# A change to a kernel

A Trainium2 kernel in raw Bass. Each change is traced through the code before it is run; then its result is given, and at the end why.

## The inputs

From the reference program:

~~~python
kernel_name = 'mk_seq_postln_d1_jaxref_r8_3d1f8f'
~~~

The reference program's inputs, by name, type and shape:

~~~text
L0_attn_x: float32 [16, 256, 128]
L0_attn_u_w: float32 [128, 384]
L0_attn_u_b: float32 [384]
L0_attn_v_w: float32 [128, 384]
L0_attn_v_b: float32 [384]
L0_attn_o_w: float32 [384, 128]
L0_attn_o_b: float32 [128]
L0_attn_pos_w: float32 [1, 64]
L0_attn_pos_b: float32 [64]
L0_attn_lw0: float32 [64, 64]
L0_attn_lb0: float32 [64]
L0_attn_lw1: float32 [64, 64]
L0_attn_lb1: float32 [64]
L0_attn_lw2: float32 [64, 64]
L0_attn_lb2: float32 [64]
L0_attn_out_w: float32 [64, 384]
L0_attn_out_b: float32 [384]
L0_ffn_slot_query: float32 [1, 16, 128]
L0_ffn_d_Wq: float32 [128, 128]
L0_ffn_d_Wk: float32 [128, 128]
L0_ffn_d_Wv: float32 [128, 128]
L0_ffn_d_Wo: float32 [128, 128]
L0_ffn_d_bq: float32 [128]
L0_ffn_d_bk: float32 [128]
L0_ffn_d_bv: float32 [128]
L0_ffn_d_bo: float32 [128]
L0_ffn_c_Wq: float32 [128, 128]
L0_ffn_c_Wk: float32 [128, 128]
L0_ffn_c_Wv: float32 [128, 128]
L0_ffn_c_Wo: float32 [128, 128]
L0_ffn_c_bq: float32 [128]
L0_ffn_c_bk: float32 [128]
L0_ffn_c_bv: float32 [128]
L0_ffn_c_bo: float32 [128]
L0_ffn_e_ln_g: float32 [16, 128]
L0_ffn_e_ln_b: float32 [16, 128]
L0_ffn_e_W1: float32 [16, 128, 512]
L0_ffn_e_b1: float32 [16, 512]
L0_ffn_e_Wg: float32 [16, 128, 512]
L0_ffn_e_bg: float32 [16, 512]
L0_ffn_e_W2: float32 [16, 512, 128]
L0_ffn_e_b2: float32 [16, 128]
~~~

## The kernel

This version passes the check below. Parts that the changes do not touch are left out, as marked.

~~~python
from contextlib import ExitStack
import numpy as np
import concourse.bass as bass
from concourse import mybir
F32 = mybir.dt.float32
BF16 = mybir.dt.bfloat16
ALU = mybir.AluOpType
ACT = mybir.ActivationFunctionType
AX = mybir.AxisListType
P = 128
B = 16
N = 256
D = 128
CH = 384
NC = CH // P
R = 64
NF = 256
NQ = NF // P
H = 16
DH = D // H
S = 16
HS = H * S
FF = 512
NFC = FF // P
ROW = 32
EG = P // ROW
GROUPS = H // EG
LN_EPS = 1e-5
RMS_EPS = 1e-8
SCALE = float(1.0 / np.sqrt(DH))
SHARED = 10752
PAIRS = B // 2
W_MAIN = {"u_w": CH, "o_w": NC * D, "u_b": NC}
W_SLOT = {"d_Wq": D, "d_WkT": D, "d_Wv": D, "d_Wo": D, "c_Wq": D, "c_Wk": D, "c_Wv": D, "c_Wo": D,
          "slotT": S, "d_bq": 1, "d_bk": 1, "d_bv": 1, "d_bo": 1, "c_bq": 1, "c_bk": 1, "c_bv": 1,
          "ln_gT": S, "ln_bT": S, "b2T": S}
W_CONST = {"ident": P, "mean": P, "headmask": HS, "diagmask": 2 * D, "pick": S}
W_POS = {"pos_w": R, "pos_b": R, "index": 2, "decay": 2, "part": 3}
ROW_V, ROW_O, ROW_C = 0, CH, CH + D
ROWS = CH + 2 * D
def columns(widths):
    at, out = 0, {}
    for name, width in widths.items():
        out[name] = slice(at, at + width)
        at += width
    return out, at
def later(j, p, k):
    return j + (p + k) // 2, (p + k) % 2
def build(nc, xT, x, v_w, w_main, w_slot, w_const, w_pos, w_lin, rows, dft_t, dft_f, dft_i, experts, bias_1, bias_g, out):
# ... lines 50 to 54 left out
    with ctx:
        def sb(name, shape, dt=F32):
            return ctx.enter_context(nc.sbuf_tensor(name, shape, dt))
        def sem(name):
            return ctx.enter_context(nc.semaphore(name))
        shared = sb("shared", [P, SHARED])
        top = [0]
        def phase():
            top[0] = 0
        def part_of(shape):
            n = int(np.prod(shape))
            v = shared[:, top[0]:top[0] + n]
            top[0] += n
            assert top[0] <= SHARED
            if len(shape) == 1:
                return v
            names = "abcd"[:len(shape)]
            return v.rearrange(f"p ({' '.join(names)}) -> p {' '.join(names)}",
                               **dict(zip(names[1:], shape[1:])))
# ... lines 74 to 79 left out
        dft_f_sb = sb("dft_f_sb", [P, 2, NF])
        dft_i_sb = sb("dft_i_sb", [P, NQ, 2, P])
        exp_sb = sb("exp_sb", [P, H, 3 * FF])
        def main(name):
            return main_sb[:, main_at[name]]
        def slot(name):
            return slot_sb[:, slot_at[name]]
        def const(name):
            return const_sb[:, const_at[name]]
        def pos(name):
            return pos_sb[:, pos_at[name]]
        ident = const("ident")
# ... lines 92 to 102 left out
        A_r = sb("A_r", [P, NQ, CH])
        A_i = sb("A_i", [P, NQ, CH])
        phase()
        xT_sb = sb("xT_sb", [P, 2, N])
        x_sb = sb("x_sb", [P, 2, N])
        v_sb = part_of([2, CH])
        vs_sb = part_of([2, CH])
        vd_sb = part_of([2, CH])
        u_sb = part_of([2, NC, N])
        rr = part_of([NQ, CH])
        ii = part_of([NQ, CH])
        ri = part_of([NQ, CH])
        ir = part_of([NQ, CH])
        Y_r = part_of([NQ, CH])
        Y_i = part_of([NQ, CH])
        odd_sb = part_of([NC, P])
        y_sb = part_of([NC, 2, P])
        g_sb = part_of([NC, 2, P])
        res_sb = sb("res_sb", [P, 2, D])
# ... lines 122 to 124 left out
        x1_sb = sb("x1_sb", [P, 2, 2, D])
        x1T_sb = sb("x1T_sb", [P, 2, N])
        v2_sb = sb("v2_sb", [P, 2, 2, D])
# ... lines 128 to 139 left out
        x1T_all = sb("x1T_all", [P, B, N])
        x1_out = nc.dram_tensor("x1_scratch", (B, P, N), F32, kind="Internal").ap()
        v2_out = nc.dram_tensor("v2_scratch", (B, P, N), F32, kind="Internal").ap()
# ... lines 143 to 148 left out
        dc = sb("dc", [P, 2])
        dcs = sb("dcs", [P, 2])
        dmax = sb("dmax", [P, 2, 2])
        dmc = sb("dmc", [P, 2, 2])
        dnb = sb("dnb", [P, 2, 2])
        dP = part_of([2, 2, N])
        dsum = sb("dsum", [P, 2, 2])
        drec = sb("drec", [P, 2, 2])
# ... lines 157 to 197 left out
        bank = [ctx.enter_context(nc.psum_tensor(f"bank{i}", [P, 512], F32)) for i in range(8)]
# ... lines 199 to 205 left out
        st_x1 = [sem("st_x10"), sem("st_x11")]
        st_x1T = [sem("st_x1T0"), sem("st_x1T1")]
        st_v2 = [sem("st_v20"), sem("st_v21")]
# ... lines 209 to 214 left out
        s_seen = sem("s_seen")
        s_ve, c_ve, e_ve, e_rstd = sem("s_ve"), sem("c_ve"), sem("e_ve"), sem("e_rstd")
        s_dq, s_dqb, s_dA, s_prep, s_pchain2 = sem("s_dq"), sem("s_dqb"), sem("s_dA"), sem("s_prep"), sem("s_pchain2")
        s_vps, s_v, s_sd = sem("s_vps"), sem("s_v"), sem("s_sd")
        s_fwd, s_prod, s_Y = sem("s_fwd"), sem("s_prod"), sem("s_Y")
        s_ups, s_u, s_inv, s_odd, s_y, s_g = (sem("s_ups"), sem("s_u"), sem("s_inv"), sem("s_odd"), sem("s_y"),
                                              sem("s_g"))
        s_ops, s_res, s_bn, s_mv, s_rstd, s_x1 = (sem("s_ops"), sem("s_res"), sem("s_bn"), sem("s_mv"),
                                                  sem("s_rstd"), sem("s_x1"))
        s_xtps, s_x1T, s_v2ps, s_v2 = sem("s_xtps"), sem("s_x1T"), sem("s_v2ps"), sem("s_v2")
        d_sps, d_max, d_mc, d_nb, d_p, d_tps, d_pT = (sem("d_sps"), sem("d_max"), sem("d_mc"), sem("d_nb"),
                                                      sem("d_p"), sem("d_tps"), sem("d_pT"))
        d_rec, d_zps, d_z, d_ops, d_o = sem("d_rec"), sem("d_zps"), sem("d_z"), sem("d_ops"), sem("d_o")
# ... lines 228 to 235 left out
        def wait(eng, semaphore, n):
            if isinstance(n, int) and n <= 0:
                return
            eng.wait_ge(semaphore, n)
        def steps(eng, step, before, after, first, last):
            def one(t):
                step(t // 2, t % 2, lambda k: 0 <= t + k < B)
            lo = before // 2
            hi = (B - after) // 2
            for t in range(first, 2 * lo):
                one(t)
            with eng.Fori(lo, hi) as j:
                step(j, 0, lambda k: True)
                step(j, 1, lambda k: True)
            for t in range(2 * hi, last):
                one(t)
        block = ctx.enter_context(nc.Block())
        @block.sync
        def _(sp):
# ... lines 255 to 266 left out
            def step(j, p, has):
                t = 2 * j + p
                ja, pa = later(j, p, -2)
                jb, pb = later(j, p, -1)
                if has(0):
                    wait(sp, l_exp[p], 16 * j)
                    sp.dma_start(exp_sb[:, bass.ds(t, 1), :].rearrange("p a f -> p (a f)"),
                                 experts[bass.ds(t, 1), :, :].rearrange("a p f -> p (a f)")).then_inc(l_exp[p], 16)
                if has(0):
                    wait(sp, s_res, t - 1)
                    sp.dma_start(x_sb[:, p, :], x[bass.ds(t, 1), :, :].rearrange("a p n -> p (a n)")
                                 ).then_inc(l_x[p], 16)
                if has(-2):
                    sp.wait_ge(s_v2, t - 1)
                    sp.dma_start(v2_out[bass.ds(2 * ja + pa, 1), :, :].rearrange("a p n -> p (a n)"),
                                 v2_sb[:, pa, :, :].rearrange("p h d -> p (h d)")).then_inc(st_v2[pa], 16)
                if has(2):
                    sp.wait_ge(s_ups, t + 1)
                    sp.dma_start(xT_sb[:, p, :], xT[bass.ds(t + 2, 1), :, :].rearrange("a p n -> p (a n)")
                                 ).then_inc(l_xT[p], 16)
                if has(-1):
                    sp.wait_ge(s_x1, t)
                    sp.dma_start(x1_out[bass.ds(2 * jb + pb, 1), :, :].rearrange("a p n -> p (a n)"),
                                 x1_sb[:, pb, :, :].rearrange("p h d -> p (h d)")).then_inc(st_x1[pb], 16)
                    sp.wait_ge(s_x1T, t)
                    sp.dma_start(x1T_all[:, bass.ds(2 * jb + pb, 1), :].rearrange("p a n -> p (a n)"),
                                 x1T_sb[:, pb, :]).then_inc(st_x1T[pb], 16)
            steps(sp, step, 4, 2, 0, B + 2)
            for p in range(2):
                sp.wait_ge(st_v2[p], 16 * PAIRS)
                sp.wait_ge(st_x1[p], 16 * PAIRS)
            sp.dma_start(eb1, bias_1).then_inc(l_bias[0], 16)
            sp.dma_start(ebg, bias_g).then_inc(l_bias[1], 16)
            def values(j, p, has):
                t = 2 * j + p
                wait(sp, d_zps, t - 1)
                sp.dma_start(v2_in[:, p, :], v2_out[bass.ds(t, 1), :, :].rearrange("a p n -> p (a n)")
                             ).then_inc(l_v2[p], 16)
            steps(sp, values, 4, 0, 0, B)
            def residuals(j, p, has):
                t = 2 * j + p
                if has(0):
                    wait(sp, c_res, t - 1)
                    sp.dma_start(x1_in[:, p, :], x1_out[bass.ds(t, 1), :, :].rearrange("a p n -> p (a n)")
                                 ).then_inc(l_x1[p], 16)
                if has(-2):
                    ja, pa = later(j, p, -2)
                    sp.wait_ge(c_y, t - 1)
                    sp.dma_start(out[bass.ds(2 * ja + pa, 1), :, :].rearrange("a p n -> p (a n)"),
                                 y_out[:, pa, :, :].rearrange("p h d -> p (h d)")).then_inc(st_out[pa], 16)
# ... lines 317 to 319 left out
        @block.tensor
        def _(pe):
            mm = nc.tensor.matmul
            def project_v(j, p):
                for h in range(2):
                    mm(bank[h][:, 0:CH], xT_sb[:, p, h * P:(h + 1) * P], vw_sb[:, :], start=True, stop=False)
                    mm(bank[h][:, 0:CH], ones_bf[:, :], row_parts[:, ROW_V:ROW_V + CH],
                       start=False, stop=True).then_inc(s_vps, 1)
            pe.wait_ge(l_const, 16)
            pe.wait_ge(l_lin, 16)
            for layer in range(4):
# ... lines 331 to 333 left out
                if layer == 0:
                    pe.wait_ge(l_xT[0], 16)
                    pe.wait_ge(l_vw, 16)
                    pe.wait_ge(s_rows, 1)
                    pe.wait_ge(s_ones, 1)
                    project_v(0, 0)
                if layer == 1:
                    pe.wait_ge(l_slot, 16)
                    mm(bank[4][:, 0:S], slot("d_Wq"), slot("slotT"), start=True, stop=True).then_inc(s_dq, 1)
                if layer == 2:
                    pe.wait_ge(s_dqb, 1)
# ... lines 345 to 364 left out
            def step(j, p, has):
                t = 2 * j + p
                if has(0):
                    pe.wait_ge(s_sd, t + 1)
                    if isinstance(t, int) and t == 0:
                        pe.wait_ge(s_A, 4)
                        pe.wait_ge(l_f, 16)
                    else:
                        pe.wait_ge(s_prod, 4 * t)
                    for q in range(NQ):
                        mm(bank[4 + q][:, 0:CH], dft_f_sb[:, 0, q * P:(q + 1) * P], vs_sb[:, p, :],
                           start=True, stop=True)
                    for q in range(NQ):
                        final = mm(bank[6 + q][:, 0:CH], dft_f_sb[:, 1, q * P:(q + 1) * P], vd_sb[:, p, :],
                                   start=True, stop=True)
                    final.then_inc(s_fwd, 1)
                if has(-2):
                    _, pa = later(j, p, -2)
                    pe.wait_ge(s_x1T, t - 1)
                    for h in range(2):
                        final = mm(bank[1][:, 256 + h * D:256 + (h + 1) * D], x1T_sb[:, pa, h * P:(h + 1) * P],
                                   slot("d_Wv"), start=True, stop=True)
                    final.then_inc(s_v2ps, 1)
                if has(1):
                    jn, pn = later(j, p, 1)
                    pe.wait_ge(l_xT[pn], 16 * (jn + 1))
                    pe.wait_ge(s_v, 2 * t + 2)
                    wait(pe, s_res, t - 1)
                    wait(pe, s_v2, t - 1)
                    project_v(jn, pn)
                if has(0):
                    if isinstance(t, int) and t == 0:
                        pe.wait_ge(l_main, 16)
                    wait(pe, s_y, 2 * t)
                    for c in range(NC):
                        o = bank[2 + c // 2][:, (c % 2) * N:(c % 2 + 1) * N]
                        mm(o, main("u_w")[:, c * P:(c + 1) * P], xT_sb[:, p, :], start=True,
                           stop=True).then_inc(s_ups, 1) if c == NC - 1 else \
                            mm(o, main("u_w")[:, c * P:(c + 1) * P], xT_sb[:, p, :], start=True, stop=True)
                if has(-1):
                    pe.wait_ge(s_g, t)
                    if has(1):
                        pe.wait_ge(s_v, 2 * t + 4)
                    wait(pe, s_res, t - 1)
                    for h in range(2):
                        o = bank[0][:, h * D:(h + 1) * D]
                        for c in range(NC):
                            mm(o, g_sb[:, c, h, :], main("o_w")[:, c * D:(c + 1) * D], start=(c == 0), stop=False)
                        final = mm(o, ones_bf[:, :], row_parts[:, ROW_O:ROW_O + D], start=False, stop=True)
                    final.then_inc(s_ops, 1)
                if has(0):
                    if isinstance(t, int) and t == 0:
                        pe.wait_ge(l_i, 16)
                    pe.wait_ge(s_u, t + 1)
# ... lines 419 to 424 left out
                    for c in range(NC):
                        for q in range(NQ):
                            final = mm(bank[3][:, c * P:(c + 1) * P], Y_i[:, q, c * P:(c + 1) * P],
                                       dft_i_sb[:, q, 1, :], start=(q == 0), stop=(q == NQ - 1))
                    final.then_inc(s_inv, 1)
                if has(-1):
                    _, pb = later(j, p, -1)
                    pe.wait_ge(s_x1, t)
                    wait(pe, s_v2, t - 1)
                    for h in range(2):
                        final = nc.tensor.transpose(bank[1][:, h * P:(h + 1) * P], x1_sb[:, pb, h, :], ident)
                    final.then_inc(s_xtps, 1)
            steps(pe, step, 4, 2, 0, B + 2)
            def scores(j, p):
                t = 2 * j + p
                wait(pe, d_p, 2 * (t - 1))
                for c in range(2):
                    final = mm(bank[p][:, c * N:(c + 1) * N], dA[:, c * P:(c + 1) * P],
                               x1T_all[:, bass.ds(t, 1), :].rearrange("p a n -> p (a n)"), start=True, stop=True)
                final.then_inc(d_sps, 1)
            for p in range(2):
                pe.wait_ge(st_x1T[p], 16 * PAIRS)
            pe.wait_ge(s_res, B)
            pe.wait_ge(s_v2, B)
            scores(0, 0)
            def dispatch(j, p, has):
                t = 2 * j + p
                if has(1):
                    scores(*later(j, p, 1))
                if has(0):
                    pe.wait_ge(d_p, 2 * t + 2)
                    wait(pe, d_pT, t - 1)
                    for h in range(2):
                        for c in range(2):
                            final = nc.tensor.transpose(bank[2 + p][:, h * HS + c * P:h * HS + (c + 1) * P],
                                                        dP[:, p, c, h * P:(h + 1) * P], ident)
                    final.then_inc(d_tps, 1)
                if has(-1):
                    jb, pb = later(j, p, -1)
                    pe.wait_ge(d_pT, t)
                    pe.wait_ge(l_v2[pb], 16 * (jb + 1))
                    wait(pe, d_z, 2 * (t - 2))
                    for c in range(2):
                        for h in range(2):
                            final = mm(bank[4 + pb][:, c * D:(c + 1) * D], dPT[:, pb, h, c * P:(c + 1) * P],
                                       v2_in[:, pb, h * D:(h + 1) * D],
                                       start=(h == 0), stop=(h == 1))
                    final.then_inc(d_zps, 1)
                if has(-2):
                    _, pa = later(j, p, -2)
                    pe.wait_ge(d_z, 2 * (t - 1))
                    wait(pe, d_o, t - 3)
                    for c in range(2):
                        final = mm(bank[6 + pa][:, 0:S], dZ[:, pa, c, :], const("pick"), start=(c == 0), stop=(c == 1))
                    final.then_inc(d_ops, 1)
# ... lines 480 to 498 left out
            def up(g):
                wait(pe, e_in, 2 * (g - 1))
                for k, w0 in ((2, 0), (4, FF)):
                    for e in range(EG):
                        final = mm(bank[k + g % 2][e * ROW:(e + 1) * ROW, :], eh[:, g * EG + e, :],
                                   exp_sb[:, g * EG + e, w0:w0 + FF], start=True, stop=True)
                    final.then_inc(e_up, 1)
            def flip(g):
                pe.wait_ge(e_ug, g + 1)
                wait(pe, e_ugT, g - 1)
                for f in range(NFC):
                    final = nc.tensor.transpose(bank[6 + g % 2][:, f * P:(f + 1) * P], eug[:, g % 2, f * P:(f + 1) * P],
                                                ident)
                final.then_inc(e_tr, 1)
            def down(g):
                pe.wait_ge(e_ugT, g + 1)
                for f in range(NFC):
                    for e in range(EG):
                        w0 = 2 * FF + f * P
                        final = mm(bank[0][e * ROW:(e + 1) * ROW, g * D:(g + 1) * D],
                                   eugT[:, g % 2, f * P + e * ROW:f * P + (e + 1) * ROW],
                                   exp_sb[:, g * EG + e, w0:w0 + P], start=(f == 0), stop=(f == NFC - 1))
                final.then_inc(e_y, 1)
# ... lines 522 to 537 left out
            def queries(j, p):
                t = 2 * j + p
                wait(pe, c_q, t)
                mm(bank[0][:, 0:N], slot("c_Wq"), x1T_all[:, bass.ds(t, 1), :].rearrange("p a n -> p (a n)"),
                   start=True, stop=True).then_inc(c_qps, 1)
# ... lines 543 to 583 left out
        def _(act):
            def silu_v():
                pass
            def v_of(j, p):
                t = 2 * j + p
                for h in range(2):
                    act.wait_ge(s_vps, 2 * t + h + 1)
                    if h == 0:
                        wait(act, s_sd, t)
                    nc.scalar.activation(v_sb[:, h, :], bank[h][:, 0:CH], ACT.Silu).then_inc(s_v, 1)
            v_of(0, 0)
            def step(j, p, has):
                t = 2 * j + p
                if has(-2):
                    ja, pa = later(j, p, -2)
                    act.wait_ge(s_v2ps, t - 1)
                    wait(act, st_v2[pa], 16 * ja)
                    nc.scalar.activation(v2_sb[:, pa, :, :].rearrange("p h d -> p (h d)"), bank[1][:, 256:512],
                                         ACT.Copy).then_inc(s_v2, 1)
                if has(1):
                    v_of(*later(j, p, 1))
                if has(0):
                    act.wait_ge(s_ups, t + 1)
                    wait(act, s_g, t - 1)
                    for c in range(NC):
                        final = nc.scalar.activation(u_sb[:, p, c, :],
                                                     bank[2 + c // 2][:, (c % 2) * N:(c % 2 + 1) * N],
                                                     ACT.Silu, bias=main("u_b")[:, c:c + 1])
                    final.then_inc(s_u, 1)
                    act.wait_ge(s_inv, t + 1)
                    wait(act, s_y, 2 * t)
                    nc.scalar.activation(odd_sb[:, :, :].rearrange("p c n -> p (c n)"), bank[3][:, 0:CH],
                                         ACT.Copy).then_inc(s_odd, 1)
                if has(-1):
                    jb, pb = later(j, p, -1)
                    act.wait_ge(s_xtps, t)
                    wait(act, st_x1T[pb], 16 * jb)
                    nc.scalar.activation(x1T_sb[:, pb, :], bank[1][:, 0:N], ACT.Copy).then_inc(s_x1T, 1)
            steps(act, step, 4, 2, 0, B + 2)
            def dispatch(j, p, has):
                t = 2 * j + p
                if has(0):
                    act.wait_ge(d_nb, t + 1)
                    wait(act, d_tps, t - 1)
                    wait(act, d_rec, t - 1)
                    for c in range(2):
                        nc.scalar.activation(dP[:, p, c, :], bank[p][:, c * N:(c + 1) * N], ACT.Exp,
                                             bias=dnb[:, p, c:c + 1], scale=SCALE,
                                             accum_out=dsum[:, p, c:c + 1]).then_inc(d_p, 1)
                    act.wait_ge(d_tps, t + 1)
                    wait(act, d_zps, t - 1)
                    nc.scalar.activation(dPT[:, p, :, :].rearrange("p h s -> p (h s)"), bank[2 + p][:, :],
                                         ACT.Copy).then_inc(d_pT, 1)
            steps(act, dispatch, 4, 0, 0, B)
            def silus(g):
                for k, buf in ((0, eu_in), (1, eg_in)):
                    act.wait_ge(e_in, 2 * g + k + 1)
                    nc.scalar.activation(buf[:, g % 2, :], buf[:, g % 2, :], ACT.Silu).then_inc(e_act, 1)
            for g in range(GROUPS + 1):
# ... lines 643 to 649 left out
            def q_out(j, p):
                t = 2 * j + p
                act.wait_ge(c_qps, t + 1)
                wait(act, c_sps, t - 1)
                nc.scalar.activation(cqT[:, p, :], bank[0][:, 0:N], ACT.Identity, bias=slot("c_bq")).then_inc(c_q, 1)
# ... lines 655 to 678 left out
        def _(pool):
# ... lines 680 to 686 left out
            for layer in range(4):
                pool.wait_ge(s_pms, layer + 1)
                tt(prms[:, 1, :], prms[:, 0, :], plus_half[:, :], ALU.pow).then_inc(s_prms, 1)
            def sums(j, p):
                t = 2 * j + p
                pool.wait_ge(s_v, 2 * t + 2)
                wait(pool, s_fwd, t - 1)
                tt(vs_sb[:, p, :], v_sb[:, 0, :], v_sb[:, 1, :], ALU.add)
                tt(vd_sb[:, p, :], v_sb[:, 0, :], v_sb[:, 1, :], ALU.subtract).then_inc(s_sd, 1)
            sums(0, 0)
            def step(j, p, has):
                t = 2 * j + p
                if has(-1):
                    _, pb = later(j, p, -1)
                    pool.wait_ge(s_y, 2 * t)
                    pool.wait_ge(s_u, t)
                    wait(pool, s_ops, t - 1)
                    tt(g_sb[:, :, :, :].rearrange("p c h n -> p c (h n)"),
                       y_sb[:, :, :, :].rearrange("p c h n -> p c (h n)"), u_sb[:, pb, :, :],
                       ALU.mult).then_inc(s_g, 1)
                if has(0):
                    wait(pool, s_inv, t)
                    pool.wait_ge(s_prod, 4 * t + 2)
                    tt(Y_r[:, :, :], rr[:, :, :], ii[:, :, :], ALU.subtract).then_inc(s_Y, 1)
                    pool.wait_ge(s_prod, 4 * t + 4)
                    tt(Y_i[:, :, :], ri[:, :, :], ir[:, :, :], ALU.add).then_inc(s_Y, 1)
                if has(-1):
                    pool.wait_ge(s_ve, t)
                    tt(rstd_sb[:, :], ve_sb[:, :], minus_half[:, :], ALU.pow).then_inc(s_rstd, 1)
                if has(1):
                    sums(*later(j, p, 1))
            steps(pool, step, 4, 2, 0, B + 1)
            pool.wait_ge(e_ve, 1)
            tt(erstd[:, :], eve[:, :], minus_half[:, :], ALU.pow).then_inc(e_rstd, 1)
            mask = const("headmask").rearrange("p (h s) -> p h s", h=H)
            pool.wait_ge(e_chain, 13)
            def blocks(j, p):
                t = 2 * j + p
                wait(pool, c_sps, t - 1)
                tt(kb[:, p, :, :], ckT[:, bass.ds(t, 1), :].to_broadcast([P, H, S]), mask, ALU.mult).then_inc(c_blk, 1)
                wait(pool, c_vops, t - 1)
                tt(vb[:, p, :, :], cvT[:, bass.ds(t, 1), :].to_broadcast([P, H, S]), mask, ALU.mult).then_inc(c_blk, 1)
            blocks(0, 0)
            def combine(j, p, has):
                t = 2 * j + p
                if has(1):
                    blocks(*later(j, p, 1))
                if has(-2):
                    pool.wait_ge(c_ve, t - 1)
                    tt(rstd_sb[:, :], ve_sb[:, :], minus_half[:, :], ALU.pow).then_inc(c_rstd, 1)
                if has(0):
                    pool.wait_ge(c_rec, t + 1)
                    wait(pool, c_tps, t - 1)
                    tt(cp[:, p, :, :].rearrange("p h (g s) -> p (h g) s", s=S), ce[:, p, :, :],
                       crec[:, p, :].unsqueeze(2).to_broadcast([P, 2 * H, S]), ALU.mult).then_inc(c_p, 1)
            steps(pool, combine, 4, 2, 0, B + 2)
        @block.vector
        def _(dve):
# ... lines 745 to 769 left out
            def link(ins):
                chain[0] += 1
                ins.then_inc(s_pchain, 1)
                dve.wait_ge(s_pchain, chain[0])
# ... lines 774 to 817 left out
            def statistics(src, n, s_src, s_stats, s_mean, s_eps):
                dve.wait_ge(s_src, n + 1)
                for h in range(2):
                    last = nc.vector.bn_stats(st_sb[:, h, :], src[:, h, :])
                last.then_inc(s_stats, 1)
                dve.wait_ge(s_stats, n + 1)
                dve.sem_inc(s_seen, 1)
                for h in range(2):
                    last = nc.vector.bn_aggr(mv_sb[:, h, :], st_sb[:, h, :])
                last.then_inc(s_mean, 1)
                dve.wait_ge(s_mean, n + 1)
                ts(ve_sb[:, :], mv_sb[:, :, 1], LN_EPS, None, ALU.add).then_inc(s_eps, 1)
            def normalise(src, dst, n, s_inverse, s_dst):
                dve.wait_ge(s_inverse, n + 1)
                for h in range(2):
                    last = ts(dst[:, h, :], src[:, h, :], mv_sb[:, h, 0:1], rstd_sb[:, h:h + 1], ALU.subtract,
                              ALU.mult)
                last.then_inc(s_dst, 1)
            def step(j, p, has):
                t = 2 * j + p
                if has(0):
                    dve.wait_ge(s_fwd, t + 1)
                    wait(dve, s_Y, 2 * t)
                    for q in range(NQ):
                        last = tt(rr[:, q, :], bank[4 + q][:, 0:CH], A_r[:, q, :], ALU.mult)
                    last.then_inc(s_prod, 1)
                    for q in range(NQ):
                        last = tt(ii[:, q, :], bank[6 + q][:, 0:CH], A_i[:, q, :], ALU.mult)
                    last.then_inc(s_prod, 1)
                    for q in range(NQ):
                        last = tt(ri[:, q, :], bank[6 + q][:, 0:CH], A_r[:, q, :], ALU.mult)
                    last.then_inc(s_prod, 1)
                    for q in range(NQ):
                        last = tt(ir[:, q, :], bank[4 + q][:, 0:CH], A_i[:, q, :], ALU.mult)
                    last.then_inc(s_prod, 1)
                if has(-1):
                    jb, pb = later(j, p, -1)
                    dve.wait_ge(l_x[pb], 16 * (jb + 1))
                    wait(dve, s_x1, t - 1)
                    dve.wait_ge(s_ops, t)
                    tt(res_sb[:, :, :].rearrange("p h d -> p (h d)"), bank[0][:, 0:2 * D],
                       x_sb[:, pb, :], ALU.add).then_inc(s_res, 1)
                    wait(dve, st_x1[pb], 16 * jb)
                    wait(dve, s_xtps, t - 2)
                    statistics(res_sb, t - 1, s_res, s_bn, s_mv, s_ve)
                    normalise(res_sb, x1_sb[:, pb, :, :], t - 1, s_rstd, s_x1)
                if has(0):
                    dve.wait_ge(s_odd, t + 1)
                    wait(dve, s_g, t)
                    even = bank[2][:, 0:CH].rearrange("p (c n) -> p c n", c=NC)
                    tt(y_sb[:, :, 0, :], even, odd_sb[:, :, :], ALU.add).then_inc(s_y, 1)
                    tt(y_sb[:, :, 1, :], even, odd_sb[:, :, :], ALU.subtract).then_inc(s_y, 1)
            steps(dve, step, 4, 2, 0, B + 1)
            def dispatch(j, p, has):
                t = 2 * j + p
                if has(0):
                    dve.wait_ge(d_sps, t + 1)
                    nc.vector.tensor_reduce(dmax[:, p, :], bank[p][:, :].rearrange("p (c n) -> p c n", c=2), AX.X,
                                            ALU.max).then_inc(d_max, 1)
                    dve.wait_ge(d_max, t + 1)
                    tt(dmc[:, p, :], dmax[:, p, :], dc[:, :], ALU.add).then_inc(d_mc, 1)
                    dve.wait_ge(d_mc, t + 1)
                    stt(dnb[:, p, :], dmc[:, p, :], -SCALE, dcs[:, :], ALU.mult, ALU.add).then_inc(d_nb, 1)
                if has(-1):
                    _, pb = later(j, p, -1)
                    dve.wait_ge(d_p, 2 * t)
                    nc.vector.reciprocal(drec[:, pb, :], dsum[:, pb, :]).then_inc(d_rec, 1)
                    dve.wait_ge(d_rec, t)
                    dve.wait_ge(d_zps, t)
                    wait(dve, d_ops, t - 2)
                    for c in range(2):
                        stt(dZ[:, pb, c, :], bank[4 + pb][:, c * D:(c + 1) * D], drec[:, pb, c:c + 1],
                            const("diagmask")[:, c * D:(c + 1) * D], ALU.mult, ALU.mult).then_inc(d_z, 1)
                if has(-2):
                    ja, pa = later(j, p, -2)
                    dve.wait_ge(d_ops, t - 1)
                    ts(dOT[:, bass.ds(2 * ja + pa, 1), :].rearrange("p a s -> p (a s)"), bank[6 + pa][:, 0:S],
                       slot("d_bv"), None, ALU.add).then_inc(d_o, 1)
            steps(dve, dispatch, 4, 2, 0, B + 2)
            def bcast(ap):
                return ap.unsqueeze(2).to_broadcast([P, ap.shape[1], B])
            en = [0]
            def elink(ins):
                en[0] += 1
                ins.then_inc(e_chain, 1)
                dve.wait_ge(e_chain, en[0])
            def grid(ap):
                return ap.rearrange("p (s b) -> p s b", b=B)
# ... lines 906 to 921 left out
            def biased(g):
                for k, buf, bias in ((2, eu_in, eb1), (4, eg_in, ebg)):
                    dve.wait_ge(e_up, 2 * g + k // 2)
                    wait(dve, e_ug, g - 1)
                    tt(buf[:, g % 2, :], bank[k + g % 2][:, :], bias[:, g, :], ALU.add).then_inc(e_in, 1)
            def products(g):
                dve.wait_ge(e_act, 2 * g + 2)
                wait(dve, e_tr, g - 1)
                tt(eug[:, g % 2, :], eu_in[:, g % 2, :], eg_in[:, g % 2, :], ALU.mult).then_inc(e_ug, 1)
# ... lines 931 to 994 left out
def kernel(**inputs):
# ... lines 996 to 1029 left out
    args = [nc.dram_tensor(k, v.shape, F32, kind="ExternalInput").ap() for k, v in arrays.items()]
    args.append(nc.dram_tensor("out", (B, P, N), F32, kind="ExternalOutput").ap())
# ... lines 1032 to 1036 left out
~~~

## The check

Each version is built for the chip and then run in the instruction-level simulator with its race detector on. The run must end, and the outputs must be finite and agree with the reference within bounds. A version can fail by a data race, a semaphore race, a deadlock, NaN or inf, wrong values, a read of memory that it has not written, or a refusal by the build. The simulator fills memory that was never written with NaN and refuses most reads of bytes that still belong to an earlier tile.

## Change 1, to the kernel above

~~~diff
--- before.py
+++ after.py
@@ -215,7 +215,7 @@
         s_seen = sem("s_seen")
         s_ve, c_ve, e_ve, e_rstd = sem("s_ve"), sem("c_ve"), sem("e_ve"), sem("e_rstd")
         s_dq, s_dqb, s_dA, s_prep, s_pchain2 = sem("s_dq"), sem("s_dqb"), sem("s_dA"), sem("s_prep"), sem("s_pchain2")
-        s_vps, s_v, s_sd = sem("s_vps"), sem("s_v"), sem("s_sd")
+        s_vps, s_v, s_sum, s_diff = sem("s_vps"), sem("s_v"), sem("s_sum"), sem("s_diff")
         s_fwd, s_prod, s_Y = sem("s_fwd"), sem("s_prod"), sem("s_Y")
         s_ups, s_u, s_inv, s_odd, s_y, s_g = (sem("s_ups"), sem("s_u"), sem("s_inv"), sem("s_odd"), sem("s_y"),
                                               sem("s_g"))
@@ -277,6 +277,9 @@
                     sp.dma_start(x_sb[:, p, :], x[bass.ds(t, 1), :, :].rearrange("a p n -> p (a n)")
                                  ).then_inc(l_x[p], 16)
                 if has(-2):
+                    sp.wait_ge(s_x1T, t - 1)
+                    sp.dma_start(x1T_all[:, bass.ds(2 * ja + pa, 1), :].rearrange("p a n -> p (a n)"),
+                                 x1T_sb[:, pa, :]).then_inc(st_x1T[pa], 16)
                     sp.wait_ge(s_v2, t - 1)
                     sp.dma_start(v2_out[bass.ds(2 * ja + pa, 1), :, :].rearrange("a p n -> p (a n)"),
                                  v2_sb[:, pa, :, :].rearrange("p h d -> p (h d)")).then_inc(st_v2[pa], 16)
@@ -285,12 +288,10 @@
                     sp.dma_start(xT_sb[:, p, :], xT[bass.ds(t + 2, 1), :, :].rearrange("a p n -> p (a n)")
                                  ).then_inc(l_xT[p], 16)
                 if has(-1):
+                    jb, pb = later(j, p, -1)
                     sp.wait_ge(s_x1, t)
                     sp.dma_start(x1_out[bass.ds(2 * jb + pb, 1), :, :].rearrange("a p n -> p (a n)"),
                                  x1_sb[:, pb, :, :].rearrange("p h d -> p (h d)")).then_inc(st_x1[pb], 16)
-                    sp.wait_ge(s_x1T, t)
-                    sp.dma_start(x1T_all[:, bass.ds(2 * jb + pb, 1), :].rearrange("p a n -> p (a n)"),
-                                 x1T_sb[:, pb, :]).then_inc(st_x1T[pb], 16)
             steps(sp, step, 4, 2, 0, B + 2)
             for p in range(2):
                 sp.wait_ge(st_v2[p], 16 * PAIRS)
@@ -320,8 +321,10 @@
         @block.tensor
         def _(pe):
             mm = nc.tensor.matmul
-            def project_v(j, p):
+            def project_v(j, p, before):
                 for h in range(2):
+                    if h == 1:
+                        wait(pe, s_x1T, before)
                     mm(bank[h][:, 0:CH], xT_sb[:, p, h * P:(h + 1) * P], vw_sb[:, :], start=True, stop=False)
                     mm(bank[h][:, 0:CH], ones_bf[:, :], row_parts[:, ROW_V:ROW_V + CH],
                        start=False, stop=True).then_inc(s_vps, 1)
@@ -336,7 +339,7 @@
                     pe.wait_ge(l_vw, 16)
                     pe.wait_ge(s_rows, 1)
                     pe.wait_ge(s_ones, 1)
-                    project_v(0, 0)
+                    project_v(0, 0, 0)
                 if layer == 1:
                     pe.wait_ge(l_slot, 16)
                     mm(bank[4][:, 0:S], slot("d_Wq"), slot("slotT"), start=True, stop=True).then_inc(s_dq, 1)
@@ -365,42 +368,42 @@
             def step(j, p, has):
                 t = 2 * j + p
                 if has(0):
-                    pe.wait_ge(s_sd, t + 1)
                     if isinstance(t, int) and t == 0:
                         pe.wait_ge(s_A, 4)
                         pe.wait_ge(l_f, 16)
                     else:
                         pe.wait_ge(s_prod, 4 * t)
+                    pe.wait_ge(s_sum, t + 1)
                     for q in range(NQ):
-                        mm(bank[4 + q][:, 0:CH], dft_f_sb[:, 0, q * P:(q + 1) * P], vs_sb[:, p, :],
-                           start=True, stop=True)
+                        final = mm(bank[4 + q][:, 0:CH], dft_f_sb[:, 0, q * P:(q + 1) * P], vs_sb[:, p, :],
+                                   start=True, stop=True)
+                    final.then_inc(s_fwd, 1)
+                    pe.wait_ge(s_diff, t + 1)
                     for q in range(NQ):
                         final = mm(bank[6 + q][:, 0:CH], dft_f_sb[:, 1, q * P:(q + 1) * P], vd_sb[:, p, :],
                                    start=True, stop=True)
                     final.then_inc(s_fwd, 1)
                 if has(-2):
                     _, pa = later(j, p, -2)
-                    pe.wait_ge(s_x1T, t - 1)
+                    pe.wait_ge(s_x1, t - 1)
+                    wait(pe, s_v2, t - 2)
                     for h in range(2):
-                        final = mm(bank[1][:, 256 + h * D:256 + (h + 1) * D], x1T_sb[:, pa, h * P:(h + 1) * P],
-                                   slot("d_Wv"), start=True, stop=True)
-                    final.then_inc(s_v2ps, 1)
+                        final = nc.tensor.transpose(bank[1][:, h * P:(h + 1) * P], x1_sb[:, pa, h, :], ident)
+                    final.then_inc(s_xtps, 1)
                 if has(1):
                     jn, pn = later(j, p, 1)
                     pe.wait_ge(l_xT[pn], 16 * (jn + 1))
                     pe.wait_ge(s_v, 2 * t + 2)
                     wait(pe, s_res, t - 1)
-                    wait(pe, s_v2, t - 1)
-                    project_v(jn, pn)
+                    project_v(jn, pn, t - 1)
                 if has(0):
                     if isinstance(t, int) and t == 0:
                         pe.wait_ge(l_main, 16)
                     wait(pe, s_y, 2 * t)
                     for c in range(NC):
-                        o = bank[2 + c // 2][:, (c % 2) * N:(c % 2 + 1) * N]
-                        mm(o, main("u_w")[:, c * P:(c + 1) * P], xT_sb[:, p, :], start=True,
-                           stop=True).then_inc(s_ups, 1) if c == NC - 1 else \
-                            mm(o, main("u_w")[:, c * P:(c + 1) * P], xT_sb[:, p, :], start=True, stop=True)
+                        final = mm(bank[2 + c // 2][:, (c % 2) * N:(c % 2 + 1) * N],
+                                   main("u_w")[:, c * P:(c + 1) * P], xT_sb[:, p, :], start=True, stop=True)
+                    final.then_inc(s_ups, 1)
                 if has(-1):
                     pe.wait_ge(s_g, t)
                     if has(1):
@@ -412,6 +415,13 @@
                             mm(o, g_sb[:, c, h, :], main("o_w")[:, c * D:(c + 1) * D], start=(c == 0), stop=False)
                         final = mm(o, ones_bf[:, :], row_parts[:, ROW_O:ROW_O + D], start=False, stop=True)
                     final.then_inc(s_ops, 1)
+                if has(-2):
+                    _, pa = later(j, p, -2)
+                    pe.wait_ge(s_x1T, t - 1)
+                    for h in range(2):
+                        final = mm(bank[1][:, 256 + h * D:256 + (h + 1) * D], x1T_sb[:, pa, h * P:(h + 1) * P],
+                                   slot("d_Wv"), start=True, stop=True)
+                    final.then_inc(s_v2ps, 1)
                 if has(0):
                     if isinstance(t, int) and t == 0:
                         pe.wait_ge(l_i, 16)
@@ -427,13 +437,6 @@
                             final = mm(bank[3][:, c * P:(c + 1) * P], Y_i[:, q, c * P:(c + 1) * P],
                                        dft_i_sb[:, q, 1, :], start=(q == 0), stop=(q == NQ - 1))
                     final.then_inc(s_inv, 1)
-                if has(-1):
-                    _, pb = later(j, p, -1)
-                    pe.wait_ge(s_x1, t)
-                    wait(pe, s_v2, t - 1)
-                    for h in range(2):
-                        final = nc.tensor.transpose(bank[1][:, h * P:(h + 1) * P], x1_sb[:, pb, h, :], ident)
-                    final.then_inc(s_xtps, 1)
             steps(pe, step, 4, 2, 0, B + 2)
             def scores(j, p):
                 t = 2 * j + p
@@ -447,10 +450,9 @@
             pe.wait_ge(s_res, B)
             pe.wait_ge(s_v2, B)
             scores(0, 0)
+            scores(0, 1)
             def dispatch(j, p, has):
                 t = 2 * j + p
-                if has(1):
-                    scores(*later(j, p, 1))
                 if has(0):
                     pe.wait_ge(d_p, 2 * t + 2)
                     wait(pe, d_pT, t - 1)
@@ -459,6 +461,8 @@
                             final = nc.tensor.transpose(bank[2 + p][:, h * HS + c * P:h * HS + (c + 1) * P],
                                                         dP[:, p, c, h * P:(h + 1) * P], ident)
                     final.then_inc(d_tps, 1)
+                if has(2):
+                    scores(*later(j, p, 2))
                 if has(-1):
                     jb, pb = later(j, p, -1)
                     pe.wait_ge(d_pT, t)
@@ -589,17 +593,23 @@
                 for h in range(2):
                     act.wait_ge(s_vps, 2 * t + h + 1)
                     if h == 0:
-                        wait(act, s_sd, t)
+                        wait(act, s_sum, t)
+                        wait(act, s_diff, t)
                     nc.scalar.activation(v_sb[:, h, :], bank[h][:, 0:CH], ACT.Silu).then_inc(s_v, 1)
             v_of(0, 0)
             def step(j, p, has):
                 t = 2 * j + p
+                if has(-1):
+                    act.wait_ge(s_inv, t)
+                    wait(act, s_y, 2 * t - 2)
+                    nc.scalar.activation(odd_sb[:, :, :].rearrange("p c n -> p (c n)"), bank[3][:, 0:CH],
+                                         ACT.Copy).then_inc(s_odd, 1)
                 if has(-2):
                     ja, pa = later(j, p, -2)
-                    act.wait_ge(s_v2ps, t - 1)
-                    wait(act, st_v2[pa], 16 * ja)
-                    nc.scalar.activation(v2_sb[:, pa, :, :].rearrange("p h d -> p (h d)"), bank[1][:, 256:512],
-                                         ACT.Copy).then_inc(s_v2, 1)
+                    act.wait_ge(s_xtps, t - 1)
+                    wait(act, st_x1T[pa], 16 * ja)
+                    wait(act, s_v2ps, t - 3)
+                    nc.scalar.activation(x1T_sb[:, pa, :], bank[1][:, 0:N], ACT.Copy).then_inc(s_x1T, 1)
                 if has(1):
                     v_of(*later(j, p, 1))
                 if has(0):
@@ -610,31 +620,33 @@
                                                      bank[2 + c // 2][:, (c % 2) * N:(c % 2 + 1) * N],
                                                      ACT.Silu, bias=main("u_b")[:, c:c + 1])
                     final.then_inc(s_u, 1)
-                    act.wait_ge(s_inv, t + 1)
-                    wait(act, s_y, 2 * t)
-                    nc.scalar.activation(odd_sb[:, :, :].rearrange("p c n -> p (c n)"), bank[3][:, 0:CH],
-                                         ACT.Copy).then_inc(s_odd, 1)
-                if has(-1):
-                    jb, pb = later(j, p, -1)
-                    act.wait_ge(s_xtps, t)
-                    wait(act, st_x1T[pb], 16 * jb)
-                    nc.scalar.activation(x1T_sb[:, pb, :], bank[1][:, 0:N], ACT.Copy).then_inc(s_x1T, 1)
+                if has(-2):
+                    ja, pa = later(j, p, -2)
+                    act.wait_ge(s_v2ps, t - 1)
+                    wait(act, st_v2[pa], 16 * ja)
+                    nc.scalar.activation(v2_sb[:, pa, :, :].rearrange("p h d -> p (h d)"), bank[1][:, 256:512],
+                                         ACT.Copy).then_inc(s_v2, 1)
             steps(act, step, 4, 2, 0, B + 2)
+            def weights(j, p):
+                t = 2 * j + p
+                act.wait_ge(d_nb, t + 1)
+                wait(act, d_tps, t - 1)
+                wait(act, d_rec, t - 1)
+                for c in range(2):
+                    nc.scalar.activation(dP[:, p, c, :], bank[p][:, c * N:(c + 1) * N], ACT.Exp,
+                                         bias=dnb[:, p, c:c + 1], scale=SCALE,
+                                         accum_out=dsum[:, p, c:c + 1]).then_inc(d_p, 1)
+            weights(0, 0)
             def dispatch(j, p, has):
                 t = 2 * j + p
-                if has(0):
-                    act.wait_ge(d_nb, t + 1)
-                    wait(act, d_tps, t - 1)
-                    wait(act, d_rec, t - 1)
-                    for c in range(2):
-                        nc.scalar.activation(dP[:, p, c, :], bank[p][:, c * N:(c + 1) * N], ACT.Exp,
-                                             bias=dnb[:, p, c:c + 1], scale=SCALE,
-                                             accum_out=dsum[:, p, c:c + 1]).then_inc(d_p, 1)
+                if has(1):
+                    weights(*later(j, p, 1))
+                if has(0):
                     act.wait_ge(d_tps, t + 1)
                     wait(act, d_zps, t - 1)
                     nc.scalar.activation(dPT[:, p, :, :].rearrange("p h s -> p (h s)"), bank[2 + p][:, :],
                                          ACT.Copy).then_inc(d_pT, 1)
-            steps(act, dispatch, 4, 0, 0, B)
+            steps(act, dispatch, 4, 2, 0, B)
             def silus(g):
                 for k, buf in ((0, eu_in), (1, eg_in)):
                     act.wait_ge(e_in, 2 * g + k + 1)
@@ -690,9 +702,8 @@
             def sums(j, p):
                 t = 2 * j + p
                 pool.wait_ge(s_v, 2 * t + 2)
-                wait(pool, s_fwd, t - 1)
-                tt(vs_sb[:, p, :], v_sb[:, 0, :], v_sb[:, 1, :], ALU.add)
-                tt(vd_sb[:, p, :], v_sb[:, 0, :], v_sb[:, 1, :], ALU.subtract).then_inc(s_sd, 1)
+                wait(pool, s_fwd, 2 * (t - 2) + 1)
+                tt(vs_sb[:, p, :], v_sb[:, 0, :], v_sb[:, 1, :], ALU.add).then_inc(s_sum, 1)
             sums(0, 0)
             def step(j, p, has):
                 t = 2 * j + p
@@ -706,15 +717,15 @@
                        ALU.mult).then_inc(s_g, 1)
                 if has(0):
                     wait(pool, s_inv, t)
-                    pool.wait_ge(s_prod, 4 * t + 2)
+                    pool.wait_ge(s_prod, 4 * t + 3)
                     tt(Y_r[:, :, :], rr[:, :, :], ii[:, :, :], ALU.subtract).then_inc(s_Y, 1)
                     pool.wait_ge(s_prod, 4 * t + 4)
                     tt(Y_i[:, :, :], ri[:, :, :], ir[:, :, :], ALU.add).then_inc(s_Y, 1)
+                if has(1):
+                    sums(*later(j, p, 1))
                 if has(-1):
                     pool.wait_ge(s_ve, t)
                     tt(rstd_sb[:, :], ve_sb[:, :], minus_half[:, :], ALU.pow).then_inc(s_rstd, 1)
-                if has(1):
-                    sums(*later(j, p, 1))
             steps(pool, step, 4, 2, 0, B + 1)
             pool.wait_ge(e_ve, 1)
             tt(erstd[:, :], eve[:, :], minus_half[:, :], ALU.pow).then_inc(e_rstd, 1)
@@ -833,23 +844,36 @@
                     last = ts(dst[:, h, :], src[:, h, :], mv_sb[:, h, 0:1], rstd_sb[:, h:h + 1], ALU.subtract,
                               ALU.mult)
                 last.then_inc(s_dst, 1)
+            def difference(j, p):
+                t = 2 * j + p
+                dve.wait_ge(s_v, 2 * t + 2)
+                wait(dve, s_fwd, 2 * (t - 1))
+                tt(vd_sb[:, p, :], v_sb[:, 0, :], v_sb[:, 1, :], ALU.subtract).then_inc(s_diff, 1)
+            difference(0, 0)
+            def unfold(t):
+                dve.wait_ge(s_odd, t)
+                wait(dve, s_g, t - 1)
+                even = bank[2][:, 0:CH].rearrange("p (c n) -> p c n", c=NC)
+                tt(y_sb[:, :, 0, :], even, odd_sb[:, :, :], ALU.add).then_inc(s_y, 1)
+                tt(y_sb[:, :, 1, :], even, odd_sb[:, :, :], ALU.subtract).then_inc(s_y, 1)
             def step(j, p, has):
                 t = 2 * j + p
-                if has(0):
-                    dve.wait_ge(s_fwd, t + 1)
+                if has(-2):
+                    ja, pa = later(j, p, -2)
+                    wait(dve, st_x1[pa], 16 * ja)
+                    wait(dve, s_xtps, t - 3)
+                    normalise(res_sb, x1_sb[:, pa, :, :], t - 2, s_rstd, s_x1)
+                if has(-1):
+                    unfold(t)
+                if has(0):
                     wait(dve, s_Y, 2 * t)
-                    for q in range(NQ):
-                        last = tt(rr[:, q, :], bank[4 + q][:, 0:CH], A_r[:, q, :], ALU.mult)
-                    last.then_inc(s_prod, 1)
-                    for q in range(NQ):
-                        last = tt(ii[:, q, :], bank[6 + q][:, 0:CH], A_i[:, q, :], ALU.mult)
-                    last.then_inc(s_prod, 1)
-                    for q in range(NQ):
-                        last = tt(ri[:, q, :], bank[6 + q][:, 0:CH], A_r[:, q, :], ALU.mult)
-                    last.then_inc(s_prod, 1)
-                    for q in range(NQ):
-                        last = tt(ir[:, q, :], bank[4 + q][:, 0:CH], A_i[:, q, :], ALU.mult)
-                    last.then_inc(s_prod, 1)
+                    for n, (o, b, a) in enumerate(((rr, 4, A_r), (ir, 4, A_i), (ii, 6, A_i), (ri, 6, A_r))):
+                        dve.wait_ge(s_fwd, 2 * t + 1 + n // 2)
+                        for q in range(NQ):
+                            last = tt(o[:, q, :], bank[b + q][:, 0:CH], a[:, q, :], ALU.mult)
+                        last.then_inc(s_prod, 1)
+                if has(1):
+                    difference(*later(j, p, 1))
                 if has(-1):
                     jb, pb = later(j, p, -1)
                     dve.wait_ge(l_x[pb], 16 * (jb + 1))
@@ -857,31 +881,30 @@
                     dve.wait_ge(s_ops, t)
                     tt(res_sb[:, :, :].rearrange("p h d -> p (h d)"), bank[0][:, 0:2 * D],
                        x_sb[:, pb, :], ALU.add).then_inc(s_res, 1)
-                    wait(dve, st_x1[pb], 16 * jb)
-                    wait(dve, s_xtps, t - 2)
                     statistics(res_sb, t - 1, s_res, s_bn, s_mv, s_ve)
-                    normalise(res_sb, x1_sb[:, pb, :, :], t - 1, s_rstd, s_x1)
-                if has(0):
-                    dve.wait_ge(s_odd, t + 1)
-                    wait(dve, s_g, t)
-                    even = bank[2][:, 0:CH].rearrange("p (c n) -> p c n", c=NC)
-                    tt(y_sb[:, :, 0, :], even, odd_sb[:, :, :], ALU.add).then_inc(s_y, 1)
-                    tt(y_sb[:, :, 1, :], even, odd_sb[:, :, :], ALU.subtract).then_inc(s_y, 1)
-            steps(dve, step, 4, 2, 0, B + 1)
+            steps(dve, step, 4, 2, 0, B + 2)
+            def bias(j, p):
+                t = 2 * j + p
+                dve.wait_ge(d_sps, t + 1)
+                wait(dve, d_p, 2 * (t - 1))
+                nc.vector.tensor_reduce(dmax[:, p, :], bank[p][:, :].rearrange("p (c n) -> p c n", c=2), AX.X,
+                                        ALU.max).then_inc(d_max, 1)
+                dve.wait_ge(d_max, t + 1)
+                tt(dmc[:, p, :], dmax[:, p, :], dc[:, :], ALU.add).then_inc(d_mc, 1)
+                dve.wait_ge(d_mc, t + 1)
+                stt(dnb[:, p, :], dmc[:, p, :], -SCALE, dcs[:, :], ALU.mult, ALU.add).then_inc(d_nb, 1)
+            bias(0, 0)
+            bias(0, 1)
             def dispatch(j, p, has):
                 t = 2 * j + p
                 if has(0):
-                    dve.wait_ge(d_sps, t + 1)
-                    nc.vector.tensor_reduce(dmax[:, p, :], bank[p][:, :].rearrange("p (c n) -> p c n", c=2), AX.X,
-                                            ALU.max).then_inc(d_max, 1)
-                    dve.wait_ge(d_max, t + 1)
-                    tt(dmc[:, p, :], dmax[:, p, :], dc[:, :], ALU.add).then_inc(d_mc, 1)
-                    dve.wait_ge(d_mc, t + 1)
-                    stt(dnb[:, p, :], dmc[:, p, :], -SCALE, dcs[:, :], ALU.mult, ALU.add).then_inc(d_nb, 1)
+                    dve.wait_ge(d_p, 2 * t + 2)
+                    wait(dve, d_z, 2 * (t - 1))
+                    nc.vector.reciprocal(drec[:, p, :], dsum[:, p, :]).then_inc(d_rec, 1)
+                if has(2):
+                    bias(*later(j, p, 2))
                 if has(-1):
                     _, pb = later(j, p, -1)
-                    dve.wait_ge(d_p, 2 * t)
-                    nc.vector.reciprocal(drec[:, pb, :], dsum[:, pb, :]).then_inc(d_rec, 1)
                     dve.wait_ge(d_rec, t)
                     dve.wait_ge(d_zps, t)
                     wait(dve, d_ops, t - 2)
~~~

### Trace

1. Hunks in order.
 - `s_sd` becomes `s_sum` and `s_diff`.
 - SP: the `x1T_all` store moves from `has(-1)` to `has(-2)`, and `jb, pb` is set again.
 - PE `project_v` gains an `s_x1T` wait before h=1 (bank 1).
 - PE step: `s_fwd` now rises twice per trip; transposes move from the end to `has(-2)` near the top; the v2 matmuls (bank 1, 256:512) move after the out projection.
 - PE dispatch: scores run two tiles ahead.
 - ACT: the odd copy is one trip late, x1T is reordered before `v_of`, v2 goes last, and `weights` runs one ahead.
 - Pool: only the sum remains; the Y_r threshold and the sums/rstd order change.
 - DVE: `difference` and `unfold` are new, normalise moves to `has(-2)`, product order is rr, ir, ii, ri, the loop ends at B+2, `bias` runs two ahead and the reciprocal is immediate.

2. Names. `s_sd` has no printed use left. SP's `ja, pa, jb, pb` are set above their use. DVE function `bias` does not disturb `biased`, whose loop variable is local. One more semaphore is small against the 256 on the core, of which some are reserved. The new DVE subtract has two SBUF inputs and an SBUF output, all from partition 0, so it is legal.

3. v_sb, vs_sb, vd_sb. ACT `v_of(t)` waits `s_sum` t and `s_diff` t, so both readers of v(t-1) are done. Sums(t) waits `s_fwd >= 2(t-2)+1`: t=2 gives 1, the vs half of tile 0, the last reader of that slot. Difference(t) waits `2(t-1)`: t=2 gives 2, both halves of tile 0. At t=15 these are 27 and 28, correct for tile 13.

4. Products. rr=4t+1, ir=4t+2, ii=4t+3, ri=4t+4. Y_r needs rr and ii, hence `4t+3`; Y_i waits 4t+4. DVE overwrites only after `s_Y >= 2t`. rr and ir read banks 4 and 5 after s_fwd 2t+1, while PE may be writing 6 and 7: different banks. PE's next write to 4..7 waits `s_prod >= 4t`.

5. Does bank 1 collide? Transposes in trip t follow project_v(t) h=1 of trip t-1, which ACT reads. The `s_v >= 2t+2` wait is printed below the transposes. But trip t first waits `s_sum >= t+1`, and sums(t) waited `s_v >= 2t+2`; that orders it. At t=16 and 17 no projection is outstanding, because trip 15 waited `s_sum >= 16`. The earlier v2 read is covered by `wait(pe, s_v2, t - 2)`. Then project_v(t+1) h=1 waits `s_x1T >= t-1`, so ACT has emptied the transposes.

6. The v2 matmuls overlap columns 256:384 of the v projection. Before them PE waits `s_v >= 2t+4` under `has(1)`, so v(t+1) is read. At t=15 there is no projection, and trip 14 waited s_v 32. They wait `s_x1T >= t-1` as well, which orders both the operand and the bank read.

7. Bank 0. project_v(t+1) waits `s_v >= 2t+2` and `s_res >= t-1`; the projection of trip t-1 set s_ops t-1 and its reader sets s_res t-1. The out projection then waits s_v 2t+4. That closes it.

8. Banks 2 and 3. u(t) waits `s_y >= 2t`, which needs s_odd t, so both the DVE and ACT reads of tile t-1 are done. The inverse waits `s_u >= t+1`. odd_sb is rewritten for tile t-1 after `s_y >= 2t-2`; y_sb after `s_g >= t-1`, pool's read of tile t-2; u_sb[p] after s_g t-1. The Y_r half of the inverse is partly left out and unchanged.

9. Normalise deferred: can mv_sb, rstd_sb or res_sb be overwritten? DVE trip t normalises tile t-2 first, with `s_rstd >= t-1`, then waits `s_x1 >= t-1` before writing res for tile t-1. bn_aggr comes later still. Pool writes rstd after `s_ve >= t`, which DVE raises after that s_x1 wait. ve_sb is rewritten after DVE saw s_rstd t-1. x1_sb[pa] waits st_x1 16·ja and `s_xtps >= t-3`: tile t-4 was transposed at count t-3. t=4 gives 1, right.

10. x1T_sb[pa]: `s_v2ps >= t-3` covers matmul readers of tile t-4 and st_x1T 16·ja the store. SP waits `s_x1T >= t-1` for tile t-2, the count it needs. x_sb[p] loads after s_res t-1. Each DMA semaphore has its next increment issued only after the consumer's wait on the previous one, by s_x1T, s_v2 or s_x1.

11. Deadlock at a middle trip t=6. PE: s_prod 24, s_sum 7 and s_diff 7 come from trip 5 of DVE, Pool and DVE. Transposes need s_x1 5, raised by DVE trip 6's first block, which needs s_rstd 5 from Pool trip 5. ACT trip 6: s_inv 6 from PE trip 5, xtps 5, then v_of(7), whose s_sum 7 and s_diff 7 exist. DVE: unfold needs s_odd 6; products need s_fwd 13 and 14, issued before any other PE wait in the trip; difference(7) needs s_v 16, reached through x1T 5; res needs s_ops 6, which needs s_g 6 from Pool after s_y 12. PE v2 needs s_x1T 5, already met; inverse needs s_u 7 and s_Y. No cycle.

12. SP in trip 6 waits s_v2 5, s_ups 7, then s_x1 6, which is DVE trip 7's first block. That block needs st_x1[1] 16·2, for tile 3, stored in SP trip 4. xT(8), needed by PE trip 7, is issued before that wait. x(6) is issued at the start of SP trip 6, needed by DVE trip 7. No cycle.

13. Ends. DVE t=16: normalise 14, unfold 16, res 15. t=17: normalise 15 with s_rstd 16, raised by Pool trip 16, its last. PE trip 17 transposes with s_x1 16; ACT and SP trip 17 finish tile 15. The rolled part covers t=4..13, so has(2) reaches tile 15 at most. First trips: t=0 skips nonpositive waits, and difference(0,0) follows s_v 2, which comes from PE layer 0. The DVE preamble is partly left out; ACT `v_of(0,0)` needs nothing from difference.

14. Dispatch slots. scores(t+2) waits `d_p >= 2(t+1)`, the two exps of tile t, and bias(t) preceded them by d_nb. scores(0,1) has no wait: bank 1 is free by `s_v2 >= B`, bank 0 by `s_res >= B`. bias(t) waits `d_p >= 2(t-1)`, so dnb[p] of t-2 is consumed. weights(t+1) needs d_tps t and d_rec t, freeing dP and dsum of tile t-1. drec[p] waits `d_z >= 2(t-1)`, both reads of tile t-2, already raised in DVE trip t-1.

15. Dispatch order at t=5: DVE recip needs d_p 12 (ACT trip 4, d_nb 6 from DVE trip 3). bias(7) needs d_sps 8, PE trip 5, after transposes needing only d_p 12 and d_pT 4. dZ(4) needs d_zps 5, PE trip 5 with d_pT 5 from ACT trip 4. All flow forward. dP lies in `shared`; its first write follows d_nb, hence s_res 16 and s_v2 16, after every reader of the old layout.

16. Weighing: no fault was found. The riskiest access is the early transpose into bank 1, closed by `pe.wait_ge(s_sum, t + 1)` transitively and `wait(pe, s_v2, t - 2)`. Arithmetic is unchanged. The forecast is a pass, with residual doubt in the left-out preamble.

Verdict before the run: it passes the check (chance of passing: 88 in 100).

### Result

The version passed the check.

## Why change 1 passed

A near version failed with a data race:

~~~text
RaceCondition: Single-core race (core 0)
WRITE(drec) without proper synchronization with prior op READ(drec) which is DVE instruction #381, but this WRITE is only synchronized with DVE instructions through #379.
Prior Instruction I-2621 : DVE TensorScalarPtr wait:S[d_zps]>=1 out=[dt.float32@shared_set+2048:[[10752, 128], [1, 128]]] in=[dt.float32@bank4_set:[[512, 128], [1, 128]], dt.float32@drec_set:[[4, 128], [1, 1]], dt.float32@const_sb_set+512:[[784, 128], [1, 128]]] op0=AluOpType.mult reverse0=False op1=AluOpType.mult reverse1=False apply_transpose=False is_tensor_scalar_addr=False is_scalar_tensor_tensor=True is_tensor_tensor_scan=False negate_second_output=False  update:S[d_z]++1
[cut]
~~~

From that version to this one:

~~~diff
--- before.py
+++ after.py
@@ -900,4 +900,5 @@
                 if has(0):
                     dve.wait_ge(d_p, 2 * t + 2)
+                    wait(dve, d_z, 2 * (t - 1))
                     nc.vector.reciprocal(drec[:, p, :], dsum[:, p, :]).then_inc(d_rec, 1)
                 if has(2):
~~~

The easiest place to break was the slot reuse of `drec`. `nc.vector.reciprocal(drec[:, p, :], ...)` now runs in `has(0)`, one trip earlier for each tile. Trip t writes the slot that the two `dZ` instructions of tile t-2 read in DVE trip t-1.

In the kernel before the change, the slot's readers ran two DVE trips earlier. `dve.wait_ge(d_ops, t - 1)` at the end of the trip between had covered them, since PE issues those matmuls only after `d_z`. After the move that wait reaches only tile t-3.

`wait(dve, d_z, 2 * (t - 1))` closes the gap. At t=2 it waits for 2, both reads of tile 0; at t=15 it waits for 28, both reads of each tile 0 to 13.

The near version lacks only this line. Its message names the read: I-2621, with `wait:S[d_zps]>=1` and `S[d_z]++1`, is the `dZ` instruction of tile 0, c=0. The write is not printed; it is likely the reciprocal of t=2. It was synchronized only through #379, short of #381.

The deciding rule comes from the message: a DVE write after a DVE read of the same bytes needs synchronization, here a semaphore wait, not only program order. The Trainium skill measures stale same-engine read-after-write. The near version on a chip: not run.

The trace in hindsight. The forecast was right. Step 14 decided it: `drec[p]` waits `d_z >= 2(t-1)`, both reads of tile t-2. Step 16 ranked bank 1 as the riskiest access, while the near run broke at `drec`; the closing line had still been found.

Step 10 is false in "Each DMA semaphore has its next increment issued only after the consumer's wait on the previous one, by s_x1T, s_v2 or s_x1". That fits `st_x1T`, `st_v2` and `st_x1`; `l_x` is gated by `s_res`, `l_xT` by `s_ups`, and `l_exp` by its own `16 * j` wait.

Steps 8 and 13 touched left-out lines: the Y_r half of the inverse and the DVE preamble. The result settles those doubts for the simulator only.

To carry over. When an instruction that rewrites a two-slot buffer moves a trip earlier, recount which readers of the old slot the waits before it still cover, readers on the same engine included, since the race detector asks for a wait or an explicit drain there.
